# A change to a kernel

A Trainium2 kernel in raw Bass. Each change is traced through the code before it is run; then its result is given, and at the end why.

## The inputs

From the reference program:

~~~python
kernel_name = 'mk_decoder_postln_d1_seqx_r8_d7e14a'
~~~

The reference program's inputs, by name, type and shape:

~~~text
x: float32 [2, 512, 128]
ctx_1024: float32 [2, 154, 128]
L0_attn_wq: float32 [128, 128]
L0_attn_wk: float32 [128, 128]
L0_attn_wv: float32 [128, 128]
L0_attn_in_proj_w: float32 [384, 128]
L0_attn_in_proj_b: float32 [384]
L0_attn_out_w: float32 [128, 128]
L0_attn_out_b: float32 [128]
L0_xattn_Wq: float32 [128, 128]
L0_xattn_bq: float32 [128]
L0_xattn_Wk: float32 [128, 128]
L0_xattn_bk: float32 [128]
L0_xattn_Wv: float32 [128, 128]
L0_xattn_bv: float32 [128]
L0_xattn_Wo: float32 [128, 128]
L0_xattn_bo: float32 [128]
L0_ffn_wg: float32 [8, 128]
L0_ffn_w1: float32 [8, 256, 128]
L0_ffn_w3: float32 [8, 256, 128]
L0_ffn_w2: float32 [8, 128, 256]
~~~

## The kernel

This version passes the check below. Parts that the changes do not touch are left out, as marked.

~~~python
import numpy as np
import concourse.bass as bass
from concourse import mybir
from contextlib import ExitStack
FP32 = mybir.dt.float32
BF16 = mybir.dt.bfloat16
FP32R = mybir.dt.float32r
U32 = mybir.dt.uint32
ALU = mybir.AluOpType
ACT = mybir.ActivationFunctionType
AX = mybir.AxisListType
B, S, D = 2, 512, 128
SC = 154
H, HD = 16, 8
G = 4
NG = H // G
QT = S // 128
E, I = 8, 256
FT = E * I // 128
WC = 4
PARTS = 3
ROWS = 3 * HD
KR = ROWS + 2
TAIL = SC - 128
NEG = -1e30
BIG = 3e38
SCALE = float(np.float32(HD) ** np.float32(-0.5))
EPS = 1e-5
NU = 2 * B * NG
W_A = {n: i for i, n in enumerate(["wq", "wk", "wv", "iq", "iqs", "ik", "iks", "iv", "ivs", "out"])}
W_X = {n: i for i, n in enumerate(["q", "qs", "k", "ks", "v", "o"])}
C_CA, C_SA = 0, S
C_FR = 2 * S
C_MASK = C_FR + 5 * 128
C_ONE = C_MASK + S
C_CQ = C_ONE + 4
C_SQ = C_CQ + S
C_CK, C_SK = C_SQ + S, C_SQ + S + SC
C_ID = C_SK + SC
C_IOTA = C_ID + 128
C_POW = C_IOTA + E
NC32 = C_POW + QT
FR_QH, FR_QL, FR_KH, FR_KL, FR_ID = range(5)
H_ID, H_SEL = 0, 128
NC16 = H_SEL + E * 128
def unit(u):
    return u // (B * NG), u // NG % B, u % NG
def unit_of(st, b, g):
    return (st * B + b) * NG + g
def a_fills(u):
    if unit(u)[0] == 0:
        kinds = (((0, 0), (1, 128)), ((2, 0),), ((3, 0),))
    else:
        kinds = (((0, 0), (1, SC)), ((2, 0), (3, SC)))
    return [(j, tiles) for tiles in kinds for j in range(G)]
def b_fills(u):
    if unit(u)[0] == 0:
        kinds = (((0, 0),), ((1, 0), (3, S - 128)), ((2, 0),))
        return [tuple((kt, j, c) for kt, c in tiles) for tiles in kinds for j in range(G)]
    return [((0, j, 0),) for j in range(G)] + [((1, None, 0),)]
def exps_of(u, kt):
    if unit(u)[0] == 0:
        return {0: range(4), 1: range(4, 8), 3: range(4, 8), 2: range(8, 12)}[kt]
    return {0: range(4), 1: [4]}[kt]
def po_bank(u):
    return u % 2 if u < NU - NG else 1
def masks(u, kt):
    return 2 * QT * u + {0: 2, 1: 4, 3: 6, 2: 8}[kt]
PART = {("q", 0): 0, ("k", 0): 1, ("q", 1): 2, ("k", 1): 3, ("c",): 4, ("x", 0): 5, ("x", 1): 6}
def part_users(n):
    key = [k for k, v in PART.items() if v == n][0]
    if key == ("c",):
        return [("SC", (g,)) for g in range(NG)]
    if key[0] == "k":
        return [("SK", (key[1], g)) for g in range(NG)]
    return [("SQ", (int(key[0] == "x"), key[1], g)) for g in range(NG)]
RINGS = {
# ... lines 78 to 83 left out
LATENCY = {"PE": 0.22, "ACT": 0.17, "DVE": 0.15, "POOL": 0.18, "SP": 0.1, "LOAD": 0.1}
def tasks():
    table = {}
    chains = {}
    def add(kind, args, stages, deps=(), late=(), after=0.0, chain=True):
        item = (kind, args)
        waits = [(0, d) for d in deps] + list(late)
        if chain and kind in chains:
            prev = chains[kind]
            for n, (engine, _) in enumerate(stages):
                waits += [(n, (prev, m)) for m, (e, _) in enumerate(table[prev][0]) if e == engine]
        chains[kind] = item
        table[item] = (stages, waits, after)
# ... lines 97 to 104 left out
    for b in range(B):
        for n, w in enumerate("qkv"):
            late = []
            if 3 * b + n >= 2:
                m = 3 * b + n - 2
                late.append((1, ((("H", (m // 3, "qk"[m % 3])) if m % 3 < 2 else ("VH", (m // 3,))), 0)))
            add("U", (b, w), [("PE", 0.86), (ROPE[b, w], ROPE_US[ROPE[b, w]])], [("LOAD", (b,))], late)
        for w in "qk":
            n = PART[w, b]
            late = [(1, (item, 0)) for item in (part_users(n - 2) if n >= 2 else [])]
            add("H", (b, w), [("PE", 1.72), ("ACT", 0.6), (LOW[b], LOW_US[LOW[b]])], [("U", (b, w)), ("LOAD", (1,))], late)
        for g in range(NG):
            add("SQ", (0, b, g), [("PE", 0.4), (COPY["SQ", 0, b, g], COPY_US[COPY["SQ", 0, b, g]])], [("H", (b, "q")), ("FR", ())])
            add("SK", (b, g), [("PE", 0.4), (COPY["SK", b, g], COPY_US[COPY["SK", b, g]])], [("H", (b, "k")), ("FR", ())])
        add("VH", (b,), [("PE", 1.72), ("DVE", 0.6)], [("U", (b, "v")), ("LOAD", (1,))])
    add("XB", (), [("POOL", 2.3)], [("LOAD", (3,))])
    add("CK", (), [("PE", 1.03), ("DVE", 1.4), ("ACT", 0.35)], [("LOAD", (3,))], [(2, (i, 0)) for i in part_users(2)])
# ... lines 122 to 126 left out
    for u in range(NU):
        st, b, g = unit(u)
        fills = a_fills(u)
        for k, (j, tiles) in enumerate(fills):
# ... lines 131 to 148 left out
            pv = [(kt, us, [("MK", (u, kt)), ("VH", (b,))]) for kt, us in ((0, 0.86), (1, 0.65), (3, 0.22), (2, 0.43))]
        else:
            pv = [(kt, 0.86, [("B", (u, exps_of(u, kt)[-1])), ("CV", ())]) for kt in range(2)]
        back = 2 if u < NU - NG else 1
        for kt, us, deps in pv:
            if u >= back:
                deps.append(("POC", (u - back,)))
            add("PV", (u, kt), [("PE", us)], deps)
        add("POC", (u,), [("ACT", 0.49)], [("PV", (u, 2 if st == 0 else 1))] + ([("OT", (u - 2,))] if u >= 2 else []))
        add("OT", (u,), [("PE", 0.44), (NORM, NORM_US)], [("POC", (u,)), ("LOAD", (3,))],
            [(1, ("ONT", row(u - 1)))] if g == 0 and u else [])
        if g < NG - 1:
            continue
# ... lines 162 to 166 left out
        if st == 0:
# ... lines 168 to 170 left out
                [("XT", (st, b)), ("CK2", ()) if b == 0 else ("CQ2", (0,))], [(2, (item, 0)) for item in users])
            add("CQ2", (b,), [("DVE", 0.6)], [("CQ", (b,))])
            for gg in range(NG):
                add("SQ", (1, b, gg), [("PE", 0.4), (COPY["SQ", 1, b, gg], COPY_US[COPY["SQ", 1, b, gg]])], [("CQ2", (b,))],
                    [(1, (("MT", (unit_of(0, b, gg),)), 0))])
        else:
            add("XT", (st, b), [("PE", 0.44), ("ACT", 1.0), ("DVE", 0.6)], [("LNX", (st, b))])
# ... lines 178 to 187 left out
    for n in range(B * E):
# ... lines 189 to 191 left out
        for n in (2 * n, 2 * n + 1):
# ... lines 193 to 197 left out
                [("XT", (1, b)), ("WS", (WC - 1,)), ("BC", (b, e))], late)
            add("F3", (b, f), [("PE", 0.69), ("DVE", 0.6)],
                [(("F1", (b, f)), 0), ("WS", (2 * WC - 1,))] + ([("F2", tile(n - 4))] if n >= 4 else []), [(1, ("F1", (b, f)))])
            add("F2", (b, f), [("PE", 0.86)], [("F3", (b, f)), ("POC", (NU - NG - 2 if b == 0 else NU - 1,)), ("W2", ())])
    for b in range(B):
        add("YE", (b,), [("ACT", 0.49)], [("F2", (b, FT - 1)), (("OP", (1, 1)), 0)] + ([(("YT", (0,)), 0)] if b else []))
        add("YT", (b,), [("PE", 0.44), ("DVE", 0.75)], [("YE", (b,))], [(1, ("LNX", (1, 1) if b == 0 else (2, 0)))])
# ... lines 205 to 208 left out
def schedule(table):
    last = lambda item: (item, len(table[item][0]) - 1)
    before, behind = {}, {}
    for item, (stages, waits, after) in table.items():
# ... lines 213 to 224 left out
    engine = {(item, n): stage[0] for item, (stages, _, _) in table.items() for n, stage in enumerate(stages)}
# ... lines 226 to 236 left out
    fills = {ring: [] for ring in RINGS}
    ends, orders, free = {}, {}, {}
    missing = {key: len(keys) for key, keys in before.items()}
    ready = {key: 0.0 for key, n in missing.items() if n == 0}
    while ready:
        best = None
        for key, est in ready.items():
            begin = max(est, free.get(engine[key], 0.0))
            item, n = key
            if n == 0 and item[0] in ring_of:
                ring, banks, _ = ring_of[item[0]]
                held = fills[ring][-2:] if banks == 2 else fills[ring][-2:-1]
                if any(k not in ends for k in held):
                    continue
                begin = max([begin] + [ends[k] + LATENCY[engine[k]] for k in held])
# ... lines 252 to 256 left out
        item, n = key
# ... lines 258 to 266 left out
            if missing[other] == 0:
                ready[other] = max(ends[k] + l for k, l in before[other])
    return orders, ends
ROPE_US = {"DVE": 1.2, "POOL": 2.5}
ROPE = {(b, w): "DVE" for b in range(B) for w in "qkv"}
LOW_US = {"DVE": 0.67, "POOL": 1.3}
LOW = {0: "DVE", 1: "DVE"}
NORM, NORM_US = "DVE", 0.55
COPY_US = {"ACT": 0.5, "POOL": 1.1}
COPY = {("SQ", st, b, g): "ACT" for st in range(2) for b in range(B) for g in range(NG)}
COPY.update({("SK", b, g): "ACT" for b in range(B) for g in range(NG)})
AHEAD = 3
WARM = 10
ORDER, ENDS = schedule(tasks())
def fill_numbers(kinds):
    numbers, n = {}, 0
    for item in ORDER["PE"]:
        if item[0] in kinds:
            numbers[item] = n
            n += kinds[item[0]][0]
    return numbers
FILL = {ring: fill_numbers(kinds) for ring, kinds in RINGS.items()}
JOB = FILL["J"]
def layer_kernel(nc, xt_d, x_d, ctxt_d, wa_d, wx_d, wg_d, bcol_d, brow_d, c32_d, c16_d, w1_d, w3_d, w2_d, out_d):
    ctx = ExitStack()
    with ctx:
        def sb(name, shape, dt=FP32):
            return ctx.enter_context(nc.sbuf_tensor(name, shape, dt))
        def shared(name, shape, dt=FP32):
            early = nc.sbuf_tensor(name, shape, dt)
            tile = early.__enter__()
            early.__exit__(None, None, None)
            return tile
        def sem(name):
            return ctx.enter_context(nc.semaphore(name))
# ... lines 302 to 309 left out
        c32 = sb("c32", [128, NC32])
# ... lines 311 to 327 left out
        w2 = sb("w2", [128, FT * 128])
# ... lines 329 to 333 left out
        warm = shared("warm", [128, 512], BF16)
        prob = sb("prob", [128, 2, 5 * S])
        prob_more = shared("prob_more", [128, 2, 5 * S])
        silu = sb("silu", [128, 2, S])
        gated = sb("gated", [128, 2, S])
        wbc = sb("wbc", [128, 2, S])
        hid = sb("hid", [128, 4, S])
        po_sb = sb("po_sb", [128, 2, S])
        rec = sb("rec", [128, 2, QT, G])
        onorm = sb("onorm", [128, QT, D])
        ot_sb = sb("ot_sb", [128, S])
        junk = sb("junk", [128, 2, S], BF16)
        z = sb("z", [128, QT, D])
        stats = sb("stats", [128, QT, 6])
        mv = sb("mv", [128, QT, 2])
# ... lines 349 to 355 left out
        yT = ot_sb[:, :]
        ident = c32[:, C_ID:C_ID + 128]
        iden16 = c16[:, H_ID:H_ID + 128]
        psA = [ctx.enter_context(nc.psum_tensor(f"psA{i}", [128, 512], FP32)) for i in range(2)]
        psB = [ctx.enter_context(nc.psum_tensor(f"psB{i}", [128, 512], FP32)) for i in range(2)]
        psO = [ctx.enter_context(nc.psum_tensor(f"psO{i}", [128, 512], FP32)) for i in range(2)]
        psJ = [ctx.enter_context(nc.psum_tensor(f"psJ{i}", [128, 512], FP32)) for i in range(2)]
        s_x0 = sem("s_x0")
        s_x1 = sem("s_x1")
        s_ca = sem("s_ca")
# ... lines 366 to 379 left out
        s_frr = sem("s_frr")
        s_xb = sem("s_xb")
        j_full = sem("j_full")
        j_done = [sem("j_done0"), sem("j_done1")]
        s_hi = sem("s_hi")
        s_lo = sem("s_lo")
        s_cres = sem("s_cres")
        s_kt = sem("s_kt")
        s_a = sem("s_a")
        a_done = [sem("a_done0"), sem("a_done1")]
        s_mp = sem("s_mp")
        s_b = sem("s_b")
        b_done = [sem("b_done0"), sem("b_done1")]
        s_mk = sem("s_mk")
        s_pv = sem("s_pv")
        s_po = sem("s_po")
# ... lines 396 to 405 left out
        s_th = sem("s_th")
        s_y = sem("s_y")
        s_yT = sem("s_yT")
        s_out = sem("s_out")
        s_dve = sem("s_dve")
        s_pool = sem("s_pool")
        block = ctx.enter_context(nc.Block())
        def job_done(eng, *item):
            n = JOB[(item[0], item[1:])] + RINGS["J"][item[0]][0] - 1
            eng.wait_ge(j_done[n % 2], n // 2 + 1)
        def job_filled(eng, item):
            eng.wait_ge(j_full, JOB[item] + RINGS["J"][item[0]][0])
        def fill_done(eng, ring, items):
            done = a_done if ring == "A" else b_done
            last = {}
            for item in items:
                n = FILL[ring][item]
                last[n % 2] = max(last.get(n % 2, 0), n // 2 + 1)
            for parity, count in sorted(last.items()):
                eng.wait_ge(done[parity], count)
        def parts_read(eng, n):
            eng.wait_ge(j_full, max(JOB[item] for item in part_users(n)) + 1)
        def prob_at(u, kt, j):
            if unit(u)[0] == 0:
                half = (prob, prob_more)[j // 2]
                base = j % 2 * 1280 + [0, 512, 1024, 896][kt]
                return half[:, u % 2, base:base + S - 128 * kt]
            n = j if kt == 0 else G
            return prob[:, u % 2, n * S:(n + 1) * S]
        def parts_made(eng, n):
            eng.wait_ge(s_hi, n + 1)
            if n < PART["c",]:
                b, w = divmod(n, 2)
                job_done(eng, "H", b, "qk"[w])
            else:
                eng.wait_ge(s_lo, n - PART["c",] + 1)
        @block.sync
        def _(sp):
            sp.dma_start(xT[:, 0, :], xt_d[:, 0, :]).then_inc(s_x0, 16)
            sp.dma_start(c32[:, C_SA:C_SA + S], c32_d[:, C_SA:C_SA + S]).then_inc(s_sa, 16)
            sp.dma_start(wa[:, 3:7, :], wa_d[:, 3:7, :]).then_inc(s_iq, 16)
            sp.dma_start(c32[:, C_FR:C_MASK], c32_d[:, C_FR:C_MASK]).then_inc(s_fr, 16)
            sp.dma_start(c32[:, C_MASK:C_CQ], c32_d[:, C_MASK:C_CQ]).then_inc(s_mask, 16)
            sp.dma_start(xT[:, 1, :], xt_d[:, 1, :]).then_inc(s_x1, 16)
            sp.dma_start(c32[:, C_ID:], c32_d[:, C_ID:]).then_inc(s_id, 16)
            sp.dma_start(ctxt[:, :, :], ctxt_d).then_inc(s_rest, 16)
            sp.dma_start(wx[:, :, :], wx_d).then_inc(s_rest, 16)
            sp.dma_start(c32[:, C_CQ:C_ID], c32_d[:, C_CQ:C_ID]).then_inc(s_rest, 16)
            sp.dma_start(wg[:, :], wg_d).then_inc(s_rest, 16)
            sp.dma_start(x_tok[:, :, :, :], x_d.rearrange("b (i p) d -> p b i d", p=128)).then_inc(s_xtok, 16)
            for kind, args in ORDER["SP"]:
                if kind == "WD":
                    c, = args
                    if c >= 2:
                        sp.wait_ge(s_wl, c - 1)
                    cols = slice(c % WC * (FT * 128 // WC), (c % WC + 1) * (FT * 128 // WC))
                    sp.dma_start(stage[:, c % 2, :], (w1_d, w3_d)[c // WC][:, cols]).then_inc(s_wd[c % 2], 16)
                elif kind == "W2":
                    sp.wait_ge(s_pv, NG)
                    sp.dma_start(w2[:, :], w2_d).then_inc(s_w2, 16)
                elif kind == "OUT":
                    b, = args
                    sp.wait_ge(s_x, 4 + b + 1)
                    sp.dma_start(out_d[b].rearrange("(i p) d -> p i d", p=128), x_tok[:, b, :, :]).then_inc(s_out, 16)
            sp.wait_ge(s_out, 16 * B)
# ... lines 471 to 473 left out
            def link(ins):
                steps[0] += 1
                ins.then_inc(s_pool, 1)
                pool.wait_ge(s_pool, steps[0])
# ... lines 478 to 548 left out
        @block.tensor
        def _(pe):
            def bank(n):
                if n >= 2:
                    pe.wait_ge(j_done[n % 2], n // 2)
                return psJ[n % 2]
            def ring_bank(ring, item):
                n = FILL[ring][item]
                banks, done = (psA, a_done) if ring == "A" else (psB, b_done)
                if n >= 2:
                    pe.wait_ge(done[n % 2], n // 2)
                return banks[n % 2]
            def three_products(ps, w, b, f):
                cols = slice(128 * f, 128 * f + 128)
                w_high, w_low = w
                nc.tensor.matmul(ps[:, :], w_high[:, cols], x_high[:, b, :], start=True, stop=False)
                nc.tensor.matmul(ps[:, :], w_high[:, cols], x_low[:, b, :], start=False, stop=False)
                return nc.tensor.matmul(ps[:, :], w_low[:, cols], x_high[:, b, :], start=False, stop=True)
            def select(ps, n, g, cols, pick_high, pick_low):
                rows = slice(32 * g, 32 * g + 32)
                nc.tensor.matmul(ps, fr[rows, pick_high, :], high[rows, n % 2, cols], start=True, stop=False)
                return nc.tensor.matmul(ps, fr[rows, pick_low, :], low[rows, n % 2, cols], start=False, stop=True)
            pe.wait_ge(s_warm, 1)
            for _ in range(WARM):
                nc.tensor.matmul(psO[1][:, 0:320], warm[:, 384:512], warm[:, 0:320], start=True, stop=True)
            waited = set()
            def loaded(ready, count):
                if ready.name not in waited:
                    waited.add(ready.name)
                    pe.wait_ge(ready, count)
            for item in ORDER["PE"]:
# ... lines 580 to 682 left out
                elif kind == "PV":
# ... lines 684 to 686 left out
                    if kt == 0:
                        if st == 0 and g == 0:
                            job_done(pe, "VH", b)
                        if st == 1 and b == 0 and g == 0:
                            job_done(pe, "CV")
                        if u >= 2:
                            pe.wait_ge(s_po, u - 1 if u < NU - NG else u)
                    if st == 0:
                        pe.wait_ge(s_mk, masks(u, kt))
                        for j in range(G):
# ... lines 697 to 777 left out
                elif kind == "F2":
                    b, f = args
                    n = FT * b + f
                    if f == 0:
                        pe.wait_ge(s_po, NU - NG - 1 if b == 0 else NU)
                        pe.wait_ge(s_w2, 16)
                    fill_done(pe, "B", [("F3", (b, f))])
                    nc.tensor.matmul(psO[b][:, :], w2[:, 128 * f:128 * f + 128], hid[:, n % 4, :], start=f == 0,
                                     stop=f == FT - 1).then_inc(s_y, 1)
                elif kind == "YT":
                    b, = args
# ... lines 789 to 794 left out
        def _(act):
            def bank(n):
                act.wait_ge(j_full, n + 1)
                return psJ[n % 2]
            def free(n, ins):
                ins.then_inc(j_done[n % 2], 1)
            act.dma_start(wa[:, 0:3, :], wa_d[:, 0:3, :]).then_inc(s_x0, 16)
            act.dma_start(c32[:, C_CA:C_CA + S], c32_d[:, C_CA:C_CA + S]).then_inc(s_ca, 16)
            act.dma_start(bcol[:, :], bcol_d).then_inc(s_iq, 16)
            act.dma_start(wa[:, 7:10, :], wa_d[:, 7:10, :]).then_inc(s_iv, 16)
            act.dma_start(c16[:, :], c16_d).then_inc(s_c16, 16)
            for item in ORDER["ACT"]:
# ... lines 807 to 848 left out
                elif kind == "B":
# ... lines 850 to 859 left out
                        dst = half[:, u % 2, first:first + cols]
                    else:
                        cols, dst = S, prob_at(u, kt, j)
                    nc.scalar.activation(dst, psB[n % 2][:, 0:cols], ACT.Exp, scale=SCALE).then_inc(b_done[n % 2], 1)
                elif kind == "POC":
                    u, = args
                    act.wait_ge(s_pv, u + 1)
# ... lines 867 to 909 left out
                elif kind == "F1":
# ... lines 911 to 913 left out
                    act.wait_ge(s_a, a + 1)
                    if n >= 2:
                        act.wait_ge(s_sg, n - 1)
                    nc.scalar.activation(silu[:, n % 2, :], psA[a % 2][:, :], ACT.Tanh, scale=0.5).then_inc(s_th, 1)
                elif kind == "YE":
                    b, = args
                    act.wait_ge(s_y, FT * (b + 1))
                    if b == 0:
                        job_filled(act, ("OP", (1, 1)))
                    else:
                        job_filled(act, ("YT", (0,)))
                    nc.scalar.activation(yT, psO[b][:, :], ACT.Copy).then_inc(s_yT, 1)
        @block.vector
        def _(dve):
            steps = [0]
            def link(ins):
                steps[0] += 1
                ins.then_inc(s_dve, 1)
                dve.wait_ge(s_dve, steps[0])
            def bank(n):
                dve.wait_ge(j_full, n + 1)
                return psJ[n % 2]
            def free(n, ins):
                ins.then_inc(j_done[n % 2], 1)
            for item in ORDER["DVE"]:
                kind, args = item
                if kind == "U":
# ... lines 941 to 966 left out
                elif kind == "CK":
# ... lines 968 to 972 left out
                        ins = nc.vector.scalar_tensor_tensor(out=tw(rest[:, k, 0:B * SC]), in0=tw(ps[:, 0:B * SC]), scalar=bcol[:, 4 + k:5 + k],
                                                             in1=c32[:, c:c + SC].unsqueeze(1).to_broadcast([128, B, SC]), op0=ALU.add, op1=ALU.mult)
                        free(n + k, ins)
                    dve.wait_ge(j_done[n % 2], n // 2 + 1)
                    dve.wait_ge(j_done[(n + 1) % 2], (n + 1) // 2 + 1)
                    nc.vector.tensor_tensor(rest[:, 0, 0:B * SC], rest[:, 0, 0:B * SC], rest[:, 1, 0:B * SC], ALU.add).then_inc(s_cres, 1)
                elif kind in ("CK2", "CQ2"):
                    n = PART["c",] if kind == "CK2" else PART["x", args[0]]
# ... lines 981 to 996 left out
                elif kind == "A":
                    u, k = args
                    st, b, g = unit(u)
                    n = FILL["A"][item]
                    j, tiles = a_fills(u)[k]
                    if u == 0 and k == 0:
                        dve.wait_ge(s_mask, 16)
                    dve.wait_ge(s_a, n + 1)
                    if k == 0 and u >= 2:
                        dve.wait_ge(s_mp, u - 1)
                    if st == 0:
                        for i, c in tiles:
                            width = 128 * (i + 1)
                            last = nc.vector.tensor_tensor_reduce(
                                out=junk[:, n % 2, c:c + width], in0=psA[n % 2][:, c:c + width], in1=c32[:, C_MASK + S - width:C_MASK + S], scale=-1.0,
                                scalar=BIG, op0=ALU.add, op1=ALU.min, accum_out=negm[:, u % 2, i, j:j + 1])
                    else:
                        i = tiles[0][0]
                        last = nc.vector.tensor_reduce(negm[:, u % 2, i:i + len(tiles), j],
                                                       psA[n % 2][:, 0:len(tiles) * SC].rearrange("p (m w) -> p m w", w=SC), AX.X, ALU.max,
                                                       negate=True)
                    last.then_inc(a_done[n % 2], 1)
                elif kind == "OT":
                    u, = args
                    st, b, g = unit(u)
# ... lines 1022 to 1029 left out
                elif kind in ("OP", "YT"):
# ... lines 1031 to 1036 left out
                    res = x_tok[:, b, :, :]
                    ins = nc.vector.tensor_tensor(z[:, :, :], ps[:, :].rearrange("p (i d) -> p i d", i=QT), res, ALU.add)
                    free(JOB[item], ins)
                    dve.wait_ge(j_done[JOB[item] % 2], JOB[item] // 2 + 1)
                    if st == 1:
                        link(nc.vector.tensor_tensor(z[:, :, :], z[:, :, :], brow[:, 3:4, :].to_broadcast([128, QT, D]), ALU.add))
                elif kind == "LN":
# ... lines 1044 to 1056 left out
                elif kind == "CQ":
# ... lines 1058 to 1063 left out
                        ins = nc.vector.scalar_tensor_tensor(out=rest[:, k, :], in0=ps[:, :], scalar=bcol[:, 2 + k:3 + k],
                                                             in1=c32[:, c:c + S], op0=ALU.add, op1=ALU.mult)
                        free(n + k, ins)
                    dve.wait_ge(j_done[n % 2], n // 2 + 1)
                    dve.wait_ge(j_done[(n + 1) % 2], (n + 1) // 2 + 1)
                    nc.vector.tensor_tensor(rest[:, 0, :], rest[:, 0, :], rest[:, 1, :], ALU.add).then_inc(s_cres, 1)
                elif kind == "LG":
                    b, = args
# ... lines 1072 to 1077 left out
                    for i in range(QT):
                        last = nc.vector.max_index(tix[:, i, :], top[:, i, :], lg[:, i, :])
                    free(job, last)
                    dve.wait_ge(j_done[job % 2], job // 2 + 1)
                    link(nc.vector.tensor_copy(gsm[:, 0, :], tix[:, :, 0]))
                    link(nc.vector.tensor_copy(gsm[:, 1, :], tix[:, :, 1]))
                    nc.vector.tensor_tensor(gsm[:, 2, :], top[:, :, 1], top[:, :, 0], ALU.subtract).then_inc(s_gd, 1)
# ... lines 1085 to 1108 left out
                elif kind == "F1":
                    b, f = args
                    n = FT * b + f
                    a = FILL["A"][item]
                    dve.wait_ge(s_th, n + 1)
                    nc.vector.scalar_tensor_tensor(out=silu[:, n % 2, :], in0=silu[:, n % 2, :], scalar=1.0, in1=psA[a % 2][:, :],
                                                   op0=ALU.add, op1=ALU.mult).then_inc(a_done[a % 2], 1)
                elif kind == "F3":
                    b, f = args
                    n = FT * b + f
                    h = FILL["B"][item]
                    dve.wait_ge(s_b, h + 1)
                    dve.wait_ge(s_sg, n + 1)
                    if n >= 4:
                        dve.wait_ge(s_y, n - 3)
                    nc.vector.tensor_tensor(hid[:, n % 4, :], psB[h % 2][:, :], gated[:, n % 2, :], ALU.mult).then_inc(b_done[h % 2], 1)
def constants():
    f = np.float32
    i = np.arange(D // 2, dtype=f)
    theta = (10000.0 ** (-2.0 * (i.astype(np.float64) - 1.0) / D)).astype(f)
    ang = np.arange(S, dtype=f)[:, None] * theta[None, :]
    c, s = np.cos(ang).astype(f), np.sin(ang).astype(f)
    c32 = np.zeros((128, NC32), f)
    c32[:, C_CA:C_CA + S] = np.repeat(c, 2, axis=1).T
    sa = np.repeat(s, 2, axis=1).T.copy()
    sa[0::2] *= -1
    c32[:, C_SA:C_SA + S] = sa
    p, dim = np.arange(128), np.arange(128) % HD
    first = p - dim % HD
    for pick, rows in ((FR_QH, (0, 1)), (FR_QL, (2,)), (FR_KH, (0, 2)), (FR_KL, (1,))):
        sel = np.zeros((128, 128), f)
        for a in rows:
            sel[p, 32 * (p % 32 // HD) + HD * a + dim] = 1
        c32[:, C_FR + 128 * pick:C_FR + 128 * pick + 128] = sel
    c32[:, C_FR + 128 * FR_ID:C_FR + 128 * FR_ID + 128] = np.eye(128)
    q, k = np.arange(128)[:, None], np.arange(128)[None, :]
    c32[:, C_MASK + S - 128:C_MASK + S] = np.where(k > q, NEG, 0)
    c32[:, C_ONE] = (p % 32 >= ROWS) & (p % 32 < KR)
    inv = (1.0 / 10000.0 ** (np.arange(0, HD, 2, dtype=np.float64) / HD)).astype(f)
    sign = np.where(dim < HD // 2, -1, 1).astype(f)[:, None]
    for n, cc, cs in ((S, C_CQ, C_SQ), (SC, C_CK, C_SK)):
        t = np.arange(n, dtype=f)
        fr = np.outer(f(10.0) * (t / f(n)), inv).astype(f)
        c32[:, cc:cc + n] = np.cos(fr).astype(f).T[dim % (HD // 2)]
        c32[:, cs:cs + n] = np.sin(fr).astype(f).T[dim % (HD // 2)] * sign
    c32[:, C_ID:C_ID + 128] = np.eye(128)
    c32[:, C_IOTA:C_IOTA + E] = np.arange(E)
    c32[:, C_POW:C_POW + QT] = -0.5
    c16 = np.zeros((128, NC16), f)
    c16[:, H_ID:H_ID + 128] = np.eye(128)
    for e in range(E):
        for a in range(PARTS):
            c16[E * a + e, H_SEL + 128 * e:H_SEL + 128 * e + 128] = 1
    return c32, c16.astype(np.dtype("bfloat16"))
def kernel(**inputs):
# ... lines 1164 to 1176 left out
    c32, c16 = constants()
# ... lines 1178 to 1187 left out
    args = [nc.dram_tensor(k + "_dram", v.shape, mybir.dt.from_np(v.dtype), kind="ExternalInput").ap() for k, v in arrays.items()]
    out = nc.dram_tensor("out_dram", (B, S, D), FP32, kind="ExternalOutput").ap()
# ... lines 1190 to 1193 left out
~~~

## The check

Each version is built for the chip and then run in the instruction-level simulator with its race detector on. The run must end, and the outputs must be finite and agree with the reference within bounds. A version can fail by a data race, a semaphore race, a deadlock, NaN or inf, wrong values, a read of memory that it has not written, or a refusal by the build. The simulator fills memory that was never written with NaN and refuses most reads of bytes that still belong to an earlier tile.

## Change 1, to the kernel above

~~~diff
--- before.py
+++ after.py
@@ -43,6 +43,8 @@
 FR_QH, FR_QL, FR_KH, FR_KL, FR_ID = range(5)
 H_ID, H_SEL = 0, 128
 NC16 = H_SEL + E * 128
+SIZE = {"A": 3, "B": 2, "O": 1, "J": 2}
+Y_AFTER = (NU - NG - 2 if SIZE["O"] == 2 else NU - 1, NU - 1)
 def unit(u):
     return u // (B * NG), u // NG % B, u % NG
 def unit_of(st, b, g):
@@ -63,7 +65,9 @@
         return {0: range(4), 1: range(4, 8), 3: range(4, 8), 2: range(8, 12)}[kt]
     return {0: range(4), 1: [4]}[kt]
 def po_bank(u):
-    return u % 2 if u < NU - NG else 1
+    return u % 2 if u < NU - NG and SIZE["O"] == 2 else SIZE["O"] - 1
+def po_back(u):
+    return 2 if u < NU - NG and SIZE["O"] == 2 else 1
 def masks(u, kt):
     return 2 * QT * u + {0: 2, 1: 4, 3: 6, 2: 8}[kt]
 PART = {("q", 0): 0, ("k", 0): 1, ("q", 1): 2, ("k", 1): 3, ("c",): 4, ("x", 0): 5, ("x", 1): 6}
@@ -108,14 +112,14 @@
             if 3 * b + n >= 2:
                 m = 3 * b + n - 2
                 late.append((1, ((("H", (m // 3, "qk"[m % 3])) if m % 3 < 2 else ("VH", (m // 3,))), 0)))
-            add("U", (b, w), [("PE", 0.86), (ROPE[b, w], ROPE_US[ROPE[b, w]])], [("LOAD", (b,))], late)
+            add("U", (b, w), [("PE", 0.86), ("DVE", 1.2)], [("LOAD", (b,))], late)
         for w in "qk":
             n = PART[w, b]
             late = [(1, (item, 0)) for item in (part_users(n - 2) if n >= 2 else [])]
-            add("H", (b, w), [("PE", 1.72), ("ACT", 0.6), (LOW[b], LOW_US[LOW[b]])], [("U", (b, w)), ("LOAD", (1,))], late)
+            add("H", (b, w), [("PE", 1.72), ("ACT", 0.6), ("DVE", 0.67)], [("U", (b, w)), ("LOAD", (1,))], late)
         for g in range(NG):
-            add("SQ", (0, b, g), [("PE", 0.4), (COPY["SQ", 0, b, g], COPY_US[COPY["SQ", 0, b, g]])], [("H", (b, "q")), ("FR", ())])
-            add("SK", (b, g), [("PE", 0.4), (COPY["SK", b, g], COPY_US[COPY["SK", b, g]])], [("H", (b, "k")), ("FR", ())])
+            add("SQ", (0, b, g), [("PE", 0.4), ("ACT", 0.5)], [("H", (b, "q")), ("FR", ())])
+            add("SK", (b, g), [("PE", 0.4), ("ACT", 0.5)], [("H", (b, "k")), ("FR", ())])
         add("VH", (b,), [("PE", 1.72), ("DVE", 0.6)], [("U", (b, "v")), ("LOAD", (1,))])
     add("XB", (), [("POOL", 2.3)], [("LOAD", (3,))])
     add("CK", (), [("PE", 1.03), ("DVE", 1.4), ("ACT", 0.35)], [("LOAD", (3,))], [(2, (i, 0)) for i in part_users(2)])
@@ -149,13 +153,13 @@
             pv = [(kt, us, [("MK", (u, kt)), ("VH", (b,))]) for kt, us in ((0, 0.86), (1, 0.65), (3, 0.22), (2, 0.43))]
         else:
             pv = [(kt, 0.86, [("B", (u, exps_of(u, kt)[-1])), ("CV", ())]) for kt in range(2)]
-        back = 2 if u < NU - NG else 1
+        back = po_back(u)
         for kt, us, deps in pv:
             if u >= back:
                 deps.append(("POC", (u - back,)))
             add("PV", (u, kt), [("PE", us)], deps)
         add("POC", (u,), [("ACT", 0.49)], [("PV", (u, 2 if st == 0 else 1))] + ([("OT", (u - 2,))] if u >= 2 else []))
-        add("OT", (u,), [("PE", 0.44), (NORM, NORM_US)], [("POC", (u,)), ("LOAD", (3,))],
+        add("OT", (u,), [("PE", 0.44), ("DVE", 0.55)], [("POC", (u,)), ("LOAD", (3,))],
             [(1, ("ONT", row(u - 1)))] if g == 0 and u else [])
         if g < NG - 1:
             continue
@@ -171,7 +175,7 @@
                 [("XT", (st, b)), ("CK2", ()) if b == 0 else ("CQ2", (0,))], [(2, (item, 0)) for item in users])
             add("CQ2", (b,), [("DVE", 0.6)], [("CQ", (b,))])
             for gg in range(NG):
-                add("SQ", (1, b, gg), [("PE", 0.4), (COPY["SQ", 1, b, gg], COPY_US[COPY["SQ", 1, b, gg]])], [("CQ2", (b,))],
+                add("SQ", (1, b, gg), [("PE", 0.4), ("ACT", 0.5)], [("CQ2", (b,))],
                     [(1, (("MT", (unit_of(0, b, gg),)), 0))])
         else:
             add("XT", (st, b), [("PE", 0.44), ("ACT", 1.0), ("DVE", 0.6)], [("LNX", (st, b))])
@@ -198,7 +202,7 @@
                 [("XT", (1, b)), ("WS", (WC - 1,)), ("BC", (b, e))], late)
             add("F3", (b, f), [("PE", 0.69), ("DVE", 0.6)],
                 [(("F1", (b, f)), 0), ("WS", (2 * WC - 1,))] + ([("F2", tile(n - 4))] if n >= 4 else []), [(1, ("F1", (b, f)))])
-            add("F2", (b, f), [("PE", 0.86)], [("F3", (b, f)), ("POC", (NU - NG - 2 if b == 0 else NU - 1,)), ("W2", ())])
+            add("F2", (b, f), [("PE", 0.86)], [("F3", (b, f)), ("POC", (Y_AFTER[b],)), ("W2", ())] + ([("YE", (0,))] if b >= SIZE["O"] else []))
     for b in range(B):
         add("YE", (b,), [("ACT", 0.49)], [("F2", (b, FT - 1)), (("OP", (1, 1)), 0)] + ([(("YT", (0,)), 0)] if b else []))
         add("YT", (b,), [("PE", 0.44), ("DVE", 0.75)], [("YE", (b,))], [(1, ("LNX", (1, 1) if b == 0 else (2, 0)))])
@@ -245,7 +249,8 @@
             item, n = key
             if n == 0 and item[0] in ring_of:
                 ring, banks, _ = ring_of[item[0]]
-                held = fills[ring][-2:] if banks == 2 else fills[ring][-2:-1]
+                n_fills = len(fills[ring])
+                held = [fills[ring][k] for k in range(n_fills - SIZE[ring], n_fills - SIZE[ring] + banks) if k >= 0]
                 if any(k not in ends for k in held):
                     continue
                 begin = max([begin] + [ends[k] + LATENCY[engine[k]] for k in held])
@@ -267,14 +272,6 @@
             if missing[other] == 0:
                 ready[other] = max(ends[k] + l for k, l in before[other])
     return orders, ends
-ROPE_US = {"DVE": 1.2, "POOL": 2.5}
-ROPE = {(b, w): "DVE" for b in range(B) for w in "qkv"}
-LOW_US = {"DVE": 0.67, "POOL": 1.3}
-LOW = {0: "DVE", 1: "DVE"}
-NORM, NORM_US = "DVE", 0.55
-COPY_US = {"ACT": 0.5, "POOL": 1.1}
-COPY = {("SQ", st, b, g): "ACT" for st in range(2) for b in range(B) for g in range(NG)}
-COPY.update({("SK", b, g): "ACT" for b in range(B) for g in range(NG)})
 AHEAD = 3
 WARM = 10
 ORDER, ENDS = schedule(tasks())
@@ -342,7 +339,7 @@
         rec = sb("rec", [128, 2, QT, G])
         onorm = sb("onorm", [128, QT, D])
         ot_sb = sb("ot_sb", [128, S])
-        junk = sb("junk", [128, 2, S], BF16)
+        junk = sb("junk", [128, SIZE["A"], S], BF16)
         z = sb("z", [128, QT, D])
         stats = sb("stats", [128, QT, 6])
         mv = sb("mv", [128, QT, 2])
@@ -356,10 +353,10 @@
         yT = ot_sb[:, :]
         ident = c32[:, C_ID:C_ID + 128]
         iden16 = c16[:, H_ID:H_ID + 128]
-        psA = [ctx.enter_context(nc.psum_tensor(f"psA{i}", [128, 512], FP32)) for i in range(2)]
-        psB = [ctx.enter_context(nc.psum_tensor(f"psB{i}", [128, 512], FP32)) for i in range(2)]
-        psO = [ctx.enter_context(nc.psum_tensor(f"psO{i}", [128, 512], FP32)) for i in range(2)]
-        psJ = [ctx.enter_context(nc.psum_tensor(f"psJ{i}", [128, 512], FP32)) for i in range(2)]
+        psA = [ctx.enter_context(nc.psum_tensor(f"psA{i}", [128, 512], FP32)) for i in range(SIZE["A"])]
+        psB = [ctx.enter_context(nc.psum_tensor(f"psB{i}", [128, 512], FP32)) for i in range(SIZE["B"])]
+        psO = [ctx.enter_context(nc.psum_tensor(f"psO{i}", [128, 512], FP32)) for i in range(SIZE["O"])]
+        psJ = [ctx.enter_context(nc.psum_tensor(f"psJ{i}", [128, 512], FP32)) for i in range(SIZE["J"])]
         s_x0 = sem("s_x0")
         s_x1 = sem("s_x1")
         s_ca = sem("s_ca")
@@ -380,16 +377,16 @@
         s_frr = sem("s_frr")
         s_xb = sem("s_xb")
         j_full = sem("j_full")
-        j_done = [sem("j_done0"), sem("j_done1")]
+        j_done = [sem(f"j_done{i}") for i in range(SIZE["J"])]
         s_hi = sem("s_hi")
         s_lo = sem("s_lo")
         s_cres = sem("s_cres")
         s_kt = sem("s_kt")
         s_a = sem("s_a")
-        a_done = [sem("a_done0"), sem("a_done1")]
+        a_done = [sem(f"a_done{i}") for i in range(SIZE["A"])]
         s_mp = sem("s_mp")
         s_b = sem("s_b")
-        b_done = [sem("b_done0"), sem("b_done1")]
+        b_done = [sem(f"b_done{i}") for i in range(SIZE["B"])]
         s_mk = sem("s_mk")
         s_pv = sem("s_pv")
         s_po = sem("s_po")
@@ -410,9 +407,10 @@
         s_dve = sem("s_dve")
         s_pool = sem("s_pool")
         block = ctx.enter_context(nc.Block())
+        def job_free(eng, n):
+            eng.wait_ge(j_done[n % SIZE["J"]], n // SIZE["J"] + 1)
         def job_done(eng, *item):
-            n = JOB[(item[0], item[1:])] + RINGS["J"][item[0]][0] - 1
-            eng.wait_ge(j_done[n % 2], n // 2 + 1)
+            job_free(eng, JOB[(item[0], item[1:])] + RINGS["J"][item[0]][0] - 1)
         def job_filled(eng, item):
             eng.wait_ge(j_full, JOB[item] + RINGS["J"][item[0]][0])
         def fill_done(eng, ring, items):
@@ -420,9 +418,9 @@
             last = {}
             for item in items:
                 n = FILL[ring][item]
-                last[n % 2] = max(last.get(n % 2, 0), n // 2 + 1)
-            for parity, count in sorted(last.items()):
-                eng.wait_ge(done[parity], count)
+                last[n % SIZE[ring]] = n // SIZE[ring] + 1
+            for place, count in sorted(last.items()):
+                eng.wait_ge(done[place], count)
         def parts_read(eng, n):
             eng.wait_ge(j_full, max(JOB[item] for item in part_users(n)) + 1)
         def prob_at(u, kt, j):
@@ -549,15 +547,16 @@
         @block.tensor
         def _(pe):
             def bank(n):
-                if n >= 2:
-                    pe.wait_ge(j_done[n % 2], n // 2)
-                return psJ[n % 2]
+                if n >= SIZE["J"]:
+                    job_free(pe, n - SIZE["J"])
+                return psJ[n % SIZE["J"]]
             def ring_bank(ring, item):
                 n = FILL[ring][item]
                 banks, done = (psA, a_done) if ring == "A" else (psB, b_done)
-                if n >= 2:
-                    pe.wait_ge(done[n % 2], n // 2)
-                return banks[n % 2]
+                place, turn = n % SIZE[ring], n // SIZE[ring]
+                if turn:
+                    pe.wait_ge(done[place], turn)
+                return banks[place]
             def three_products(ps, w, b, f):
                 cols = slice(128 * f, 128 * f + 128)
                 w_high, w_low = w
@@ -570,7 +569,7 @@
                 return nc.tensor.matmul(ps, fr[rows, pick_low, :], low[rows, n % 2, cols], start=False, stop=True)
             pe.wait_ge(s_warm, 1)
             for _ in range(WARM):
-                nc.tensor.matmul(psO[1][:, 0:320], warm[:, 384:512], warm[:, 0:320], start=True, stop=True)
+                nc.tensor.matmul(psO[-1][:, 0:320], warm[:, 384:512], warm[:, 0:320], start=True, stop=True)
             waited = set()
             def loaded(ready, count):
                 if ready.name not in waited:
@@ -689,8 +688,8 @@
                             job_done(pe, "VH", b)
                         if st == 1 and b == 0 and g == 0:
                             job_done(pe, "CV")
-                        if u >= 2:
-                            pe.wait_ge(s_po, u - 1 if u < NU - NG else u)
+                        if u >= po_back(u):
+                            pe.wait_ge(s_po, u - po_back(u) + 1)
                     if st == 0:
                         pe.wait_ge(s_mk, masks(u, kt))
                         for j in range(G):
@@ -779,10 +778,12 @@
                     b, f = args
                     n = FT * b + f
                     if f == 0:
-                        pe.wait_ge(s_po, NU - NG - 1 if b == 0 else NU)
+                        pe.wait_ge(s_po, Y_AFTER[b] + 1)
+                        if b >= SIZE["O"]:
+                            pe.wait_ge(s_yT, b)
                         pe.wait_ge(s_w2, 16)
                     fill_done(pe, "B", [("F3", (b, f))])
-                    nc.tensor.matmul(psO[b][:, :], w2[:, 128 * f:128 * f + 128], hid[:, n % 4, :], start=f == 0,
+                    nc.tensor.matmul(psO[b % SIZE["O"]][:, :], w2[:, 128 * f:128 * f + 128], hid[:, n % 4, :], start=f == 0,
                                      stop=f == FT - 1).then_inc(s_y, 1)
                 elif kind == "YT":
                     b, = args
@@ -795,9 +796,9 @@
         def _(act):
             def bank(n):
                 act.wait_ge(j_full, n + 1)
-                return psJ[n % 2]
+                return psJ[n % SIZE["J"]]
             def free(n, ins):
-                ins.then_inc(j_done[n % 2], 1)
+                ins.then_inc(j_done[n % SIZE["J"]], 1)
             act.dma_start(wa[:, 0:3, :], wa_d[:, 0:3, :]).then_inc(s_x0, 16)
             act.dma_start(c32[:, C_CA:C_CA + S], c32_d[:, C_CA:C_CA + S]).then_inc(s_ca, 16)
             act.dma_start(bcol[:, :], bcol_d).then_inc(s_iq, 16)
@@ -860,7 +861,7 @@
                         dst = half[:, u % 2, first:first + cols]
                     else:
                         cols, dst = S, prob_at(u, kt, j)
-                    nc.scalar.activation(dst, psB[n % 2][:, 0:cols], ACT.Exp, scale=SCALE).then_inc(b_done[n % 2], 1)
+                    nc.scalar.activation(dst, psB[n % SIZE["B"]][:, 0:cols], ACT.Exp, scale=SCALE).then_inc(b_done[n % SIZE["B"]], 1)
                 elif kind == "POC":
                     u, = args
                     act.wait_ge(s_pv, u + 1)
@@ -914,7 +915,7 @@
                     act.wait_ge(s_a, a + 1)
                     if n >= 2:
                         act.wait_ge(s_sg, n - 1)
-                    nc.scalar.activation(silu[:, n % 2, :], psA[a % 2][:, :], ACT.Tanh, scale=0.5).then_inc(s_th, 1)
+                    nc.scalar.activation(silu[:, n % 2, :], psA[a % SIZE["A"]][:, :], ACT.Tanh, scale=0.5).then_inc(s_th, 1)
                 elif kind == "YE":
                     b, = args
                     act.wait_ge(s_y, FT * (b + 1))
@@ -922,7 +923,7 @@
                         job_filled(act, ("OP", (1, 1)))
                     else:
                         job_filled(act, ("YT", (0,)))
-                    nc.scalar.activation(yT, psO[b][:, :], ACT.Copy).then_inc(s_yT, 1)
+                    nc.scalar.activation(yT, psO[b % SIZE["O"]][:, :], ACT.Copy).then_inc(s_yT, 1)
         @block.vector
         def _(dve):
             steps = [0]
@@ -932,9 +933,9 @@
                 dve.wait_ge(s_dve, steps[0])
             def bank(n):
                 dve.wait_ge(j_full, n + 1)
-                return psJ[n % 2]
+                return psJ[n % SIZE["J"]]
             def free(n, ins):
-                ins.then_inc(j_done[n % 2], 1)
+                ins.then_inc(j_done[n % SIZE["J"]], 1)
             for item in ORDER["DVE"]:
                 kind, args = item
                 if kind == "U":
@@ -973,8 +974,8 @@
                         ins = nc.vector.scalar_tensor_tensor(out=tw(rest[:, k, 0:B * SC]), in0=tw(ps[:, 0:B * SC]), scalar=bcol[:, 4 + k:5 + k],
                                                              in1=c32[:, c:c + SC].unsqueeze(1).to_broadcast([128, B, SC]), op0=ALU.add, op1=ALU.mult)
                         free(n + k, ins)
-                    dve.wait_ge(j_done[n % 2], n // 2 + 1)
-                    dve.wait_ge(j_done[(n + 1) % 2], (n + 1) // 2 + 1)
+                    job_free(dve, n)
+                    job_free(dve, n + 1)
                     nc.vector.tensor_tensor(rest[:, 0, 0:B * SC], rest[:, 0, 0:B * SC], rest[:, 1, 0:B * SC], ALU.add).then_inc(s_cres, 1)
                 elif kind in ("CK2", "CQ2"):
                     n = PART["c",] if kind == "CK2" else PART["x", args[0]]
@@ -998,6 +999,7 @@
                     u, k = args
                     st, b, g = unit(u)
                     n = FILL["A"][item]
+                    p = n % SIZE["A"]
                     j, tiles = a_fills(u)[k]
                     if u == 0 and k == 0:
                         dve.wait_ge(s_mask, 16)
@@ -1008,14 +1010,14 @@
                         for i, c in tiles:
                             width = 128 * (i + 1)
                             last = nc.vector.tensor_tensor_reduce(
-                                out=junk[:, n % 2, c:c + width], in0=psA[n % 2][:, c:c + width], in1=c32[:, C_MASK + S - width:C_MASK + S], scale=-1.0,
+                                out=junk[:, p, c:c + width], in0=psA[p][:, c:c + width], in1=c32[:, C_MASK + S - width:C_MASK + S], scale=-1.0,
                                 scalar=BIG, op0=ALU.add, op1=ALU.min, accum_out=negm[:, u % 2, i, j:j + 1])
                     else:
                         i = tiles[0][0]
                         last = nc.vector.tensor_reduce(negm[:, u % 2, i:i + len(tiles), j],
-                                                       psA[n % 2][:, 0:len(tiles) * SC].rearrange("p (m w) -> p m w", w=SC), AX.X, ALU.max,
+                                                       psA[p][:, 0:len(tiles) * SC].rearrange("p (m w) -> p m w", w=SC), AX.X, ALU.max,
                                                        negate=True)
-                    last.then_inc(a_done[n % 2], 1)
+                    last.then_inc(a_done[p], 1)
                 elif kind == "OT":
                     u, = args
                     st, b, g = unit(u)
@@ -1037,7 +1039,7 @@
                     res = x_tok[:, b, :, :]
                     ins = nc.vector.tensor_tensor(z[:, :, :], ps[:, :].rearrange("p (i d) -> p i d", i=QT), res, ALU.add)
                     free(JOB[item], ins)
-                    dve.wait_ge(j_done[JOB[item] % 2], JOB[item] // 2 + 1)
+                    job_free(dve, JOB[item])
                     if st == 1:
                         link(nc.vector.tensor_tensor(z[:, :, :], z[:, :, :], brow[:, 3:4, :].to_broadcast([128, QT, D]), ALU.add))
                 elif kind == "LN":
@@ -1064,8 +1066,8 @@
                         ins = nc.vector.scalar_tensor_tensor(out=rest[:, k, :], in0=ps[:, :], scalar=bcol[:, 2 + k:3 + k],
                                                              in1=c32[:, c:c + S], op0=ALU.add, op1=ALU.mult)
                         free(n + k, ins)
-                    dve.wait_ge(j_done[n % 2], n // 2 + 1)
-                    dve.wait_ge(j_done[(n + 1) % 2], (n + 1) // 2 + 1)
+                    job_free(dve, n)
+                    job_free(dve, n + 1)
                     nc.vector.tensor_tensor(rest[:, 0, :], rest[:, 0, :], rest[:, 1, :], ALU.add).then_inc(s_cres, 1)
                 elif kind == "LG":
                     b, = args
@@ -1078,7 +1080,7 @@
                     for i in range(QT):
                         last = nc.vector.max_index(tix[:, i, :], top[:, i, :], lg[:, i, :])
                     free(job, last)
-                    dve.wait_ge(j_done[job % 2], job // 2 + 1)
+                    job_free(dve, job)
                     link(nc.vector.tensor_copy(gsm[:, 0, :], tix[:, :, 0]))
                     link(nc.vector.tensor_copy(gsm[:, 1, :], tix[:, :, 1]))
                     nc.vector.tensor_tensor(gsm[:, 2, :], top[:, :, 1], top[:, :, 0], ALU.subtract).then_inc(s_gd, 1)
@@ -1111,8 +1113,8 @@
                     n = FT * b + f
                     a = FILL["A"][item]
                     dve.wait_ge(s_th, n + 1)
-                    nc.vector.scalar_tensor_tensor(out=silu[:, n % 2, :], in0=silu[:, n % 2, :], scalar=1.0, in1=psA[a % 2][:, :],
-                                                   op0=ALU.add, op1=ALU.mult).then_inc(a_done[a % 2], 1)
+                    nc.vector.scalar_tensor_tensor(out=silu[:, n % 2, :], in0=silu[:, n % 2, :], scalar=1.0, in1=psA[a % SIZE["A"]][:, :],
+                                                   op0=ALU.add, op1=ALU.mult).then_inc(a_done[a % SIZE["A"]], 1)
                 elif kind == "F3":
                     b, f = args
                     n = FT * b + f
@@ -1121,7 +1123,7 @@
                     dve.wait_ge(s_sg, n + 1)
                     if n >= 4:
                         dve.wait_ge(s_y, n - 3)
-                    nc.vector.tensor_tensor(hid[:, n % 4, :], psB[h % 2][:, :], gated[:, n % 2, :], ALU.mult).then_inc(b_done[h % 2], 1)
+                    nc.vector.tensor_tensor(hid[:, n % 4, :], psB[h % SIZE["B"]][:, :], gated[:, n % 2, :], ALU.mult).then_inc(b_done[h % SIZE["B"]], 1)
 def constants():
     f = np.float32
     i = np.arange(D // 2, dtype=f)
~~~

### Trace

1. Hunks in order.
- Constants: `SIZE` (A 3, B 2, O 1, J 2) and `Y_AFTER`.
- `po_bank` and the new `po_back`: psO bank and reuse distance.
- `tasks`: names such as `ROPE` become literals with equal values, and F2 gains the edge `("YE", (0,))`.
- `schedule`: `held` is computed from `SIZE`. The ROPE, LOW, NORM and COPY tables are deleted.
- `junk` gets three slots. psA/psB/psO/psJ and the `*_done` lists are sized by `SIZE`.
- `job_free`, `fill_done`, `bank` and `ring_bank` get new modular arithmetic. Warm-up writes `psO[-1]`.
- PV and F2 waits on `s_po` change, and `s_yT` is added for F2.
- ACT and DVE bank and semaphore indices use `SIZE`.
Partly left out: kernel, schedule, tasks.

2. Space. PSUM takes 3+2+1+2 = 8 tensors of [128, 512] FP32, 2 KiB each. The Trainium skill's PSUM page gives 8 banks of 2 KiB per partition, so the use is exact. `junk` grows from 2048 to 3072 bytes per partition. Does that disturb an alias? `prob_more` is released early, so later tensors lie on it: 2*2560*4 = 20480 bytes. `silu` 4096 + `gated` 4096 + `wbc` 4096 + `hid` 8192 = 20480, so the overlay ends before `po_sb`, and `junk` comes later still. The overlay is unmoved.

3. Ring A by hand. PE: `place, turn = n % SIZE[ring], n // SIZE[ring]`, with a wait only `if turn`. Fills 0, 1, 2 take banks 0, 1, 2 with no wait. Fill 3 takes bank 0 and waits a_done0 >= 1, which fill 0 raised. Fill 7 is place 1, turn 2, and waits a_done1 >= 2, from fills 1 and 4. The last fill has the same form. DVE increments `a_done[p]` for A and `a_done[a % SIZE["A"]]` for F1, and reads the same place; ACT's Tanh reads `psA[a % SIZE["A"]]`. Each place receives one increment per fill, and the next fill there waits for it.

4. Can two writes meet in `junk`? Fill n and fill n+3 share `junk[:, p]`. DVE's fill n+3 waits `s_a >= n+4`, PE's fill n+3 waits on a_done of fill n, and that is DVE's completion of the write. Inside one fill, tiles (0,0) and (1,128) write columns 0:128 and 128:384, which are disjoint. Ordered.

5. `fill_done` drops the `max`. Could a later item lower a count? Stage chaining in `add` makes each kind follow table order on PE, so successive A items have rising n. For 12 stage-0 fills at n = 0..11 the results are place 0: 4, place 1: 4, place 2: 4, covering all of them. F2 passes a single F3. The other call sites are left out; a list in chain order gives the former value.

6. Ring J and ring B stay at 2. `job_free(pe, n - 2)` waits `j_done[n % 2] >= (n-2)//2 + 1`, which equals n//2, the old value. `job_free(dve, n + 1)` equals the removed wait. B at n = 5: place 1, turn 2, same as before.

7. `held`. For one bank and A: n_fills = 3 gives range(0, 1), fill 0, which matches bank 0. With n_fills = 2 it gives range(-1, 0), empty after `k >= 0`. For J with two banks and n_fills = 6: fills 4 and 5, as `[-2:]` gave. The model agrees with the hardware waits.

8. Bank psO. `po_bank(u)` is 0 for every u, and `po_back(u)` is 1. PV(1) waits s_po >= 1, PV(8) waits s_po >= 8, PV(15) waits s_po >= 15, so each follows the previous POC read. The table carries `("POC", (u - back,))` alike. Warm-up now hits psO[0] before PV(0): both are TensorE writes, in program order on PE, and no other engine has read the bank yet. Formerly psO[0] was used without warm-up, so no warm-up content is needed there.

9. F2. `Y_AFTER` = (15, 15), NU = 16. F2(0,0) waits s_po >= 16, after POC(15). F2(1,0) waits s_po >= 16 and `s_yT >= 1`, raised by YE(0) when its read of psO[0] completes. YE(0) waits s_y >= 16, FT = 16, all of batch 0's matmuls. Then batch 1 starts with `start=f == 0`, and YE(1) waits s_y >= 32. Both share `psO[b % 1]` = psO[0]. No overwrite before the read.

10. Does the s_yT wait close a cycle? YE(0) needs F2(0,15) and the OP(1,1) fill, and neither needs F2(1,·). YT(0) needs YE(0), and YE(1) needs YT(0). F3(1,f) may wait for F2(1,f-4), but F2(1,f-4) is not behind F3(1,f) in the edges. The edge `b >= SIZE["O"]` puts the same wait into the schedule, so PE's in-order stream places YE(0)'s prerequisites first. Acyclic.

11. Can F1 fills starve unit 15's A fills, now that F2(0,0) waits for POC(15)? `hid` has four slots, so F3(0,4) needs F2(0,0). `gated` has two, so its product 6 needs F3(4). Tanh 8 waits s_sg >= 7. F1(8) and F1(9) could thus sit in ring A unread. Bank reuse is round-robin, so an A fill three places behind F1(8) would stop, and unit 15 feeds F2(0,0). This is possible only if the schedule puts F1(8) on PE with two or more A fills still to come. F1 depends on XT(1,0) and on `("BC", (b, e))`, which follow unit 11's whole normalisation and router path, while A of units 12 to 15 is held only by `s_mp >= u-1`. Eight F1 tiles must pass first as well. A's fills should be ahead, but the late edges of F1 and the selection rule are left out. An open risk, not a shown fault.

12. Deleted names: every printed use (ROPE_US, LOW, COPY, NORM) is replaced in the diff with an equal value, since all engines chosen in ROPE, LOW, COPY and NORM were DVE or ACT. Left-out lines cannot be checked. The index changes feed `matmul`, `activation` and vector operations with whole banks as before, so engine access to PSUM is as legal as it was.

13. Forecast. No certain fault follows from the printed lines. The most exposed new access is F2(1,0) writing psO[0] while YE(0) reads it, closed by `pe.wait_ge(s_yT, b)`. The remaining doubt is the ring A starvation of step 11, which would show as a failed schedule or a hang. The version is expected to pass.

Verdict before the run: it passes the check (chance of passing: 82 in 100).

### Result

The version passed the check. It also gave the right result on a Trainium2 chip.

## Why change 1 passed

A near version failed with a data race:

~~~text
PsumBankConflict: PSUM bank conflict (core 0): Activation READ(psO0) and the earlier PE WRITE(psO0) both use PSUM bank 5, partitions 0-31, and nothing orders them: the earlier instruction is PE instruction #1067 and engine Activation is only synchronized with PE instructions through #1059.
Prior Instruction I-2366 :  PE Matmult wait:S[b_done0]>=77 out=[dt.float32@psO0_set:[[512, 128], [1, 512]]] in=[dt.float32@hid_set:[[2048, 128], [1, 512]], dt.float32@w2_set:[[2048, 128], [1, 128]]] start_tensor_calc=True stop_tensor_calc=False tile_size=(128, 128) tile_position=(0, 0)  update:S[s_y]++1
[cut]
~~~

From that version to this one:

~~~diff
--- before.py
+++ after.py
@@ -203,5 +203,5 @@
             add("F3", (b, f), [("PE", 0.69), ("DVE", 0.6)],
                 [(("F1", (b, f)), 0), ("WS", (2 * WC - 1,))] + ([("F2", tile(n - 4))] if n >= 4 else []), [(1, ("F1", (b, f)))])
-            add("F2", (b, f), [("PE", 0.86)], [("F3", (b, f)), ("POC", (Y_AFTER[b],)), ("W2", ())])
+            add("F2", (b, f), [("PE", 0.86)], [("F3", (b, f)), ("POC", (Y_AFTER[b],)), ("W2", ())] + ([("YE", (0,))] if b >= SIZE["O"] else []))
     for b in range(B):
         add("YE", (b,), [("ACT", 0.49)], [("F2", (b, FT - 1)), (("OP", (1, 1)), 0)] + ([(("YT", (0,)), 0)] if b else []))
@@ -780,4 +780,6 @@
                     if f == 0:
                         pe.wait_ge(s_po, Y_AFTER[b] + 1)
+                        if b >= SIZE["O"]:
+                            pe.wait_ge(s_yT, b)
                         pe.wait_ge(s_w2, 16)
                     fill_done(pe, "B", [("F3", (b, f))])
~~~

The change leaves psO one bank, so `psO[b % SIZE["O"]]` is psO[0] for both batches. The easiest break is F2(1,0): with `start=f == 0` it overwrites batch 0's sum while YE(0) still has to read it. The wait on s_po does not help, because `Y_AFTER` is (15, 15) and both batches wait only for `s_po >= 16`. What protects the read is `pe.wait_ge(s_yT, b)`: for b = 1 it needs the increment that YE(0) attaches to its ACT read. The scheduler edge `("YE", (0,))` places YE(0), and so its prerequisite OP(1,1), before F2(1,0). Without it the table would not hold F2(1,0) behind YE(0).

The near version lacks exactly these two pieces. Its message names an Activation READ(psO0) and an earlier PE Matmult that reads `w2_set` and `hid_set` with `start_tensor_calc=True` and `S[s_y]++`: likely F2(1,0) against YE(0). Activation is synchronized only through #1059, the writer is #1067. Bank 5 fits psO0 behind three psA and two psB banks. The deciding rule, two engines on one bank with nothing ordering them, comes from the message; the Trainium skill's PSUM page states the collision for one bank and quadrant. Formerly batch 1 had its own bank, psO[1].

The trace in hindsight. Step 9 decided it, with step 10 for the order; its counts recompute: s_po 16, s_yT 1, s_y 16 and 32.

Step 11 is false in "held only by `s_mp >= u-1`": the A work also waits for `s_a >= n + 1` on DVE and for a_done on PE. Its open risk is answered by `if any(k not in ends for k in held)`, which places no fill before the earlier reader of its bank is scheduled; the pass agrees for this order. Step 12 is false in "whole banks as before": exps read `[:, 0:cols]` and A reads `c:c + width`, slices in both versions.

Steps 5, 11 and 12 rested partly on left-out lines.

To carry over. When a change folds two PSUM accumulators into one bank, check that the second group's `start` matmul waits for the first group's evacuation, and that the scheduler's table carries the same edge as the semaphore wait.
